# A change to a kernel

A Trainium2 kernel in raw Bass. Each change is traced through the code before it is run; then its result is given, and at the end why.

## The inputs

From the reference program:

~~~python
kernel_name = 'mk_adaln_d2_jaxref_r8_abd6d9'
~~~

The reference program's inputs, by name, type and shape:

~~~text
L0_attn_x: float32 [1, 1024, 256]
L0_attn_Wq: float32 [2048, 256]
L0_attn_Wk: float32 [512, 256]
L0_attn_Wv: float32 [512, 256]
L0_attn_Wo: float32 [256, 2048]
L0_attn_q_scale: float32 [128]
L0_attn_k_scale: float32 [128]
L0_ffn_w_gate: float32 [256, 64]
L0_ffn_w_shared_up: float32 [256, 128]
L0_ffn_w_shared_down: float32 [64, 256]
L0_ffn_w_up: float32 [64, 256, 64]
L0_ffn_w_down: float32 [64, 32, 256]
L0_c: float32 [1, 256]
L0_wmod: float32 [256, 1536]
L1_attn_log_A_diag: float32 [128]
L1_attn_B_mat: float32 [128, 256]
L1_attn_C_mat: float32 [256, 128]
L1_attn_D_vec: float32 [256]
L1_attn_ln_w: float32 [256]
L1_attn_ln_b: float32 [256]
L1_ffn_gate_weight: float32 [8, 256]
L1_ffn_gate_up_proj: float32 [8, 1024, 256]
L1_ffn_down_proj: float32 [8, 256, 512]
L1_c: float32 [1, 256]
L1_wmod: float32 [256, 1536]
~~~

## The kernel

This version passes the check below. Parts that the changes do not touch are left out, as marked.

~~~python
import concourse.bass as bass
from concourse import mybir
from contextlib import ExitStack
F32 = mybir.dt.float32
F32R = mybir.dt.float32r
BF16 = mybir.dt.bfloat16
I32 = mybir.dt.int32
U32 = mybir.dt.uint32
ALU = mybir.AluOpType
ACT = mybir.ActivationFunctionType
AX = mybir.AxisListType
P = 128
T, D = 1024, 256
NT = T // P
KC = D // P
NG, HPG, HD = 4, 4, 128
E0, H0, TOPK0, CAP = 64, 32, 6, 128
HS = 64
E1, H1, TOPK1 = 8, 512, 2
EPT0 = P // H0
IT0 = E0 // EPT0
NSTATE = 128
QKV = HPG * HD + 2 * HD
PAIRS = TOPK1 * NT
SLOTS1 = P
NB1 = (T * TOPK1 + E1 * (SLOTS1 - 1)) // SLOTS1
NXG = 6
NYO = 3
UNUSED = 4096
MASKED = -1e30
EPS_Q = 1e-6
EPS_LN = 1e-5
RSQRT_SEED = float(0x5F3759DF)
NEWTON = 3
STEPS = 2 * HPG * 4
TLAG = 2
PVLAG = 6
RLAG = 8
OLAG = 10
WOLAG = 12
PIECES = [[[0], [1], [2, 3]], [[0, 1, 2, 3], [4, 5], [6, 7]]]
NP = 3
NB = 3
def step_of(n):
    m, qi = divmod(n, 4)
    return m, m // HPG, m % HPG, qi
def blocks(n):
    m, c, h, qi = step_of(n)
    return 4 * c + qi + 1
def transposed_groups(n):
    k = blocks(n)
    return [(u, 4 * u, min(4, k - 4 * u)) for u in range((k + 3) // 4)]
TG_BEFORE = [0]
for _n in range(STEPS):
    TG_BEFORE.append(TG_BEFORE[-1] + len(transposed_groups(_n)))
TGS = TG_BEFORE[-1]
def unit_base(m):
    return m if m < HPG else HPG + 2 * (m - HPG)
def pieces_until_free(unit):
    if unit < HPG:
        return NP * unit + NP
    m, second = divmod(unit - HPG, 2)
    return NP * (m + HPG) + (NP if second else 1)
def head_at(n, lag):
    m, r = divmod(n - lag, 4)
    return m if r == 0 and 0 <= m < 2 * HPG else None
# ... lines 67 to 83 left out
BANK_ORDER, BANK_AT = banks_of_transposes()
NUNITS = 3
def program(nc, x_d, w_attn_d, w_out_d, qk_scale_d, gate0_d, ffn0_d, c_d, wmod_d, const_d,
            ssm_vec_d, bmat_d, cmat_d, lnwb_d, gate1_d, gate_up_d, down1_d, out_d, wt0_d, rows1_d, pairs1_d):
    ctx = ExitStack()
    def sem(name):
        return ctx.enter_context(nc.semaphore(name))
    def keep(name, shape, dt=F32):
        return ctx.enter_context(nc.sbuf_tensor(name, shape, dt))
    with ctx:
# ... lines 94 to 117 left out
        def stage(*specs):
            with ExitStack() as s:
                return [s.enter_context(nc.sbuf_tensor(name, shape, dt)) for name, shape, dt in specs]
# ... lines 121 to 126 left out
        def weights(name, shape, dt=F32):
            return first_layer.enter_context(nc.sbuf_tensor(name, shape, dt))
# ... lines 129 to 177 left out
        x_b = keep("x_b", [P, NT, D])
        (w_raw, w_hi, w_lo, wbc, th, fa, fb, fc, hid_hi, hid_lo, wT) = stage(
            ("w_raw", [P, NB, 6 * P], F32), ("w_hi", [P, NB, 6 * P], F32R), ("w_lo", [P, NB, 6 * P], F32R),
            ("wbc", [P, NB, T], F32), ("th", [P, 2, 512], F32), ("fa", [P, 2, 512], F32),
            ("fb", [P, 2, 512], F32), ("fc", [P, 2, 512], F32),
            ("hid_hi", [P, 2, 512], F32R), ("hid_lo", [P, 2, 512], F32R), ("wT", [E0, T], F32))
        (wgu, th1, fa1, hid1, slot_hot, block_hot, block_eq, chosen, at_pair, ends, count_i, pos_i, in_block, block_at,
         block_end, owner, code, token_f, empty, token_i, pair_i, owner_i, wpair) = stage(
# ... lines 186 to 197 left out
        ps = ctx.enter_context(nc.psum_tensor("ps", [P, 8, 512], F32))
# ... lines 199 to 210 left out
        (gate_loaded, logits_done, logits_exp, shifted, sel_ready, counted, wc_ready,
         wc_transposed, wT_ready, wT_stored, w_ready, up_done, tanh_done, silu_done, gated, weighted,
         hid_hi_done, hid_lo_done, down_done, ssm_loaded, a_step, u_done, scanned, hc_done, z_ready,
         z_transposed, stored) = [sem(n) for n in (
            "gate_loaded logits_done logits_exp shifted sel_ready counted wc_ready "
            "wc_transposed wT_ready wT_stored w_ready up_done tanh_done silu_done gated weighted "
            "hid_hi_done hid_lo_done down_done ssm_loaded a_step u_done scanned hc_done z_ready "
            "z_transposed stored").split()]
        w_raw_in = [sem(f"w_raw_in{b}") for b in range(NB)]
        wbc_in = [sem(f"wbc_in{b}") for b in range(NB)]
        w_high = sem("w_high")
        xg_in = [sem(f"xg_in{b}") for b in range(NXG)]
# ... lines 223 to 242 left out
        FF = [dict(total=1 + IT0, base=0, wused=(0,) * NB, cused=(-1,) + (0,) * (NB - 1), reuse=NB)]
        def walk(eng, f, body, start=0):
            for pos in range(start, FF[f]["total"]):
                body(pos, pos // NB, pos)
        block = ctx.enter_context(nc.Block())
        @block.sync
        def _(sp):
# ... lines 250 to 261 left out
            def load_weights(f, src, pos, low):
                if low >= FF[f]["reuse"]:
                    sp.wait_ge(w_ready, pos + (FF[f]["base"] - NB + 1))
                sp.dma_start(w_raw[:, low % NB, :], src[pos]).then_inc(w_raw_in[low % NB], 16)
            def load_combine(f, row, pos, low):
                if low >= FF[f]["reuse"]:
                    sp.wait_ge(weighted, pos * 2 + 2 * (FF[f]["base"] - NB + 1))
                sp.dma_start(wbc[:, low % NB, :], row).then_inc(wbc_in[low % NB], 16)
            sp.wait_ge(y_added, 4 * NG)
            sp.dma_start(wgate[:], gate0_d).then_inc(gate_loaded, 16)
            for pos in range(NB):
                load_weights(0, ffn0_d, pos, pos)
            for kc in range(KC):
                sp.dma_start(wmod1[kc], wmod_d[:, 1, kc, :]).then_inc(mod1_loaded, 16)
            sp.dma_start(svec[:], ssm_vec_d).then_inc(ssm_loaded, 16)
            sp.dma_start(bT[:], bmat_d).then_inc(ssm_loaded, 16)
            sp.dma_start(cT[:], cmat_d).then_inc(ssm_loaded, 16)
            sp.dma_start(lnwb[:], lnwb_d.unsqueeze(0).to_broadcast([P, 2, D])).then_inc(ssm_loaded, 16)
            sp.dma_start(wgate1[:], gate1_d).then_inc(ssm_loaded, 16)
            sp.dma_start(wdn[:], down1_d).then_inc(w1_loaded, 16)
            sp.wait_ge(wT_ready, 1)
            sp.dma_start(wt0_d, wT[0:E0, :]).then_inc(wT_stored, 16)
            sp.wait_ge(wT_stored, 16)
            rows0 = wt0_d.rearrange("(i e) t -> i e t", e=EPT0)
            def tile0(pos, turn, low):
                if low >= NB:
                    load_weights(0, ffn0_d, pos, low)
                load_combine(0, rows0[pos - 1].unsqueeze(1).to_broadcast([EPT0, H0, T]), pos, low)
            walk(sp, 0, tile0, start=1)
            sp.wait_ge(down_done, 2 * (1 + IT0))
            for e in range(E1):
                sp.dma_start(wgu[:, e, :], gate_up_d[:, e, :]).then_inc(w1_loaded, 16)
            rows1 = rows1_d.rearrange("(t p) d -> p t d", p=P)
            for hf in range(2):
                sp.wait_ge(ln_normed, 3 * NT + 4 * hf + 4)
                sp.dma_start(rows1[:, 4 * hf:4 * hf + 4, :], xn_b[:, 4 * hf:4 * hf + 4, :]).then_inc(rows_stored, 16)
            for b in range(NYO):
                sp.wait_ge(yo_out[b], 16 * len(range(b, NB1, NYO)))
            pairs1 = pairs1_d.rearrange("(k t p) d -> k p t d", k=TOPK1, p=P)
            for hf in range(2):
                for k in range(TOPK1):
                    sp.dma_start(y_pair[k][:, 4 * hf:4 * hf + 4, :],
                                 pairs1[k, :, 4 * hf:4 * hf + 4, :]).then_inc(y_in[2 * hf + k], 16)
            out_rows = out_d.rearrange("(t p) d -> p t d", p=P)
            for hf in range(2):
                sp.wait_ge(x_out, hf + 1)
                sp.dma_start(out_rows[:, 4 * hf:4 * hf + 4, :], x[:, 4 * hf:4 * hf + 4, :]).then_inc(stored, 16)
            sp.wait_ge(stored, 32)
        NORM_STEPS = 2 * (2 + 3 * NEWTON) + 1 + (4 + 3 * NEWTON)
        @block.gpsimd
        def _(pool):
            nc.gpsimd.memset(one[:], 1.0).then_inc(one_ready, 1)
            pool.wait_ge(one_ready, 1)
            def split(raw, hi, lo, raw_in, value, high, high_value, ready):
                pool.wait_ge(raw_in, value)
                nc.gpsimd.tensor_tensor(hi, raw, one[:].to_broadcast(list(raw.shape)) if len(raw.shape) == 2 else
                                        one[:].unsqueeze(2).to_broadcast(list(raw.shape)),
                                        ALU.mult).then_inc(high, 1)
                pool.wait_ge(high, high_value)
                nc.gpsimd.tensor_tensor(lo, raw, hi, ALU.subtract).then_inc(ready, 1)
            pool.wait_ge(wqkv_high, 1)
            nc.gpsimd.tensor_tensor(wqkv_lo[:], wqkv_raw[:], wqkv_hi[:], ALU.subtract).then_inc(wqkv_ready, 1)
            split(wo_raw[:], wo_hi[:], wo_lo[:], wo_raw_in, 16, wo_high, 1, wo_ready)
            def outputs_low(g):
                for m in range(2 * HPG):
                    pool.wait_ge(oT_hi_done, g * 2 * HPG + (m + 1))
                    nc.gpsimd.tensor_tensor(oT_lo[:, m % HPG, :], o_f[:], oT_hi[:, m % HPG, :],
                                            ALU.subtract).then_inc(oT_lo_done, 1)
            def normalise_keys(g):
                pool.wait_ge(keys_copied, g * NT + NT)
                pool.wait_ge(qk_norm_step, g * NORM_STEPS + (2 + 3 * NEWTON))
                for b in range(2):
                    half = k_f[:, 4 * b:4 * b + 4, :]
                    nc.gpsimd.tensor_tensor(half, half, rs_y[:, 4 * b:4 * b + 4].unsqueeze(2).to_broadcast(
                        [P, 4, HD]), ALU.mult).then_inc(k_normed, 1)
            with pool.Fori(0, NG - 1) as g:
                normalise_keys(g)
                pool.wait_ge(projected, g * NT + NT)
                split(wqkv_raw[:], wqkv_hi[:], wqkv_lo[:], wqkv_raw_in, g * 16 + 32, wqkv_high, g + 2, wqkv_ready)
                outputs_low(g)
                pool.wait_ge(wo_done, g * 4 + 4)
                split(wo_raw[:], wo_hi[:], wo_lo[:], wo_raw_in, g * 16 + 32, wo_high, g + 2, wo_ready)
            def ffn_weights(f):
                base, wused = FF[f]["base"], FF[f]["wused"]
                def tile(pos, turn, low):
                    b = low % NB
                    if low >= FF[f]["reuse"]:
                        pool.wait_ge(down_done, pos * 2 + 2 * (base - NB + 1))
                    pool.wait_ge(w_raw_in[b], turn * 16 + 16 * (wused[b] + 1))
                    down_rows = w_raw[:, b, 4 * P:]
                    nc.gpsimd.tensor_tensor(down_rows, down_rows, gates[:, 2 * f + 1, :],
                                            ALU.mult).then_inc(w_scaled, 1)
                    pool.wait_ge(w_scaled, pos + (base + 1))
                    pool.wait_ge(w_high, pos + 1)
                    nc.gpsimd.tensor_tensor(w_lo[:, b, :], w_raw[:, b, :], w_hi[:, b, :],
                                            ALU.subtract).then_inc(w_ready, 1)
                walk(pool, f, tile)
            normalise_keys(NG - 1)
            outputs_low(NG - 1)
            pool.wait_ge(y_added, 4 * NG)
            ffn_weights(0)
            pool.wait_ge(gates1_ready, 2)
            pool.wait_ge(x_kept, 2)
            nc.gpsimd.tensor_tensor(x_b[:], x[:], lnwb[:, 1:2, :].to_broadcast([P, NT, D]),
                                    ALU.add).then_inc(x_shifted, 1)
            pool.wait_ge(slots_ready, 1)
            pool.wait_ge(rows_stored, 32)
            ahead = NXG - 1
            for b in range(NB1 + ahead):
                if b < NB1:
                    if b >= NXG:
                        pool.wait_ge(xg_transposed, b - NXG + 1)
                    nc.gpsimd.indirect_dma_start(
                        out=xg[:, b % NXG, :], out_offset=None, in_=rows1_d,
                        in_offset=bass.IndirectOffsetOnAxis(ap=token_i[:, b:b + 1], axis=0)
                    ).then_inc(xg_in[b % NXG], 16)
                if b >= ahead:
                    d = b - ahead
                    pool.wait_ge(y_ready, d + 1)
                    nc.gpsimd.indirect_dma_start(
                        out=pairs1_d, out_offset=bass.IndirectOffsetOnAxis(ap=pair_i[:, d:d + 1], axis=0),
                        in_=yo[:, d % NYO, :], in_offset=None, bounds_check=TOPK1 * T - 1, oob_is_err=False
                    ).then_inc(yo_out[d % NYO], 16)
        @block.scalar
        def _(act):
            act.dma_start(x[:], x_d.rearrange("(t p) d -> p t d", p=P)).then_inc(x_loaded, 16)
            act.wait_ge(setup_loaded, 48)
            nc.scalar.activation(cth[:], ccol[:], ACT.Tanh, scale=0.5).then_inc(c_tanh, 1)
            nc.scalar.activation(ident[:], const[:, 0:P], ACT.Copy)
            nc.scalar.activation(ident_b[:], const[:, 0:P], ACT.Copy)
            nc.scalar.activation(mask_b[:], const[:, P:2 * P], ACT.Copy)
            nc.scalar.activation(before_b[:], const[:, 2 * P:3 * P], ACT.Copy)
            nc.scalar.activation(iota128[:], const[:, 3 * P:3 * P + NB1], ACT.Copy, scale=float(SLOTS1))
            nc.scalar.activation(row_id[:], const[:, 4 * P:4 * P + 1], ACT.Copy)
            nc.scalar.activation(iota[:], const[:, 3 * P:4 * P], ACT.Copy).then_inc(consts_ready, 1)
            def modulate(n, layer, col):
                hT = hT_of[n]
                if n == 0:
                    act.wait_ge(mod_ready, 1)
                for hf in range(2):
                    for kc in range(KC):
                        b = 2 * hf + kc
                        act.wait_ge(ln_transposed, 4 * n + b + 1)
                        cols = hT[:, kc, hf * 512:hf * 512 + 512]
                        nc.scalar.activation(cols, ps[:, 4 + b, :], ACT.Identity,
                                             bias=modc[:, layer, col + kc:col + kc + 1],
                                             scale=opc[:, layer, col + 2 + kc:col + 3 + kc]
                                             ).then_inc(h_full, 1)
                        if n >= 2:
                            continue
                        act.wait_ge(h_full, 4 * n + b + 1)
                        nc.scalar.activation(hT_hi[:, kc, hf * 512:hf * 512 + 512], cols,
                                             ACT.Copy).then_inc(h_hi, 1)
            act.wait_ge(wqkv_raw_in, 16)
            nc.scalar.activation(wqkv_hi[:], wqkv_raw[:], ACT.Copy).then_inc(wqkv_high, 1)
            modulate(0, 0, 0)
            with act.Fori(0, NG) as g:
                for t in range(NT):
                    act.wait_ge(kv_projected, g * NT + (t + 1))
                    nc.scalar.activation(sqk[:], ps[:, t % 4, 0:HD], ACT.Square,
                                         accum_out=rk_in[:, t:t + 1]).then_inc(key_sums, 1)
                    nc.scalar.activation(v_hi[:, t, :], ps[:, t % 4, HD:2 * HD], ACT.Copy).then_inc(v_split, 1)
                    act.wait_ge(key_sums, g * NT + (t + 1))
                def q_high(t):
                    act.wait_ge(q_transposed, g * NT + (t + 1))
                    nc.scalar.activation(qT_hi[:, :, t * P:(t + 1) * P],
                                         ps[:, 4 + t % 2, :].rearrange("p (h t) -> p h t", h=HPG),
                                         ACT.Copy, scale=qks[:, 0:1]).then_inc(qT_hi_done, 1)
                for t in range(NT):
                    act.wait_ge(projected, g * NT + (t + 1))
                    if t >= 1:
                        act.wait_ge(square_sums, g * NT + t)
                    nc.scalar.activation(sq[:], ps[:, t % 2, :], ACT.Square).then_inc(squares, 1)
                    if t >= 2:
                        act.wait_ge(q_transposed, g * NT + (t - 1))
                    nc.scalar.activation(q_f[:, t % 2, :], ps[:, t % 2, :], ACT.Copy).then_inc(q_copied, 1)
                    if t >= 1:
                        q_high(t - 1)
                    if t >= NT - 2:
                        b = t - (NT - 2)
                        act.wait_ge(k_transposed, g * 2 + (b + 1))
                        nc.scalar.activation(kT_hi[:, b * 512:(b + 1) * 512], ps[:, 2 + b, :], ACT.Copy,
                                             scale=qks[:, 1:2]).then_inc(kT_hi_done, 1)
                q_high(NT - 1)
                for n in range(STEPS + WOLAG - 3):
                    for what, place in BANK_AT.get(n, []):
                        if what[0] == "p":
# ... lines 449 to 454 left out
                            nc.scalar.activation(pT_hi[:, unit % NUNITS, 0:nb, qi * P:(qi + 1) * P],
                                                 ps[:, 4 + place % 2, 0:nb * P].rearrange("p (j t) -> p j t", j=nb),
                                                 ACT.Copy).then_inc(pT_hi_done, 1)
                        elif what[0] == "r":
                            m = what[1]
                            act.wait_ge(r_spread, g * 2 * HPG + (m + 1))
# ... lines 461 to 485 left out
            def weights_high(pos):
                act.wait_ge(w_scaled, pos + 1)
                nc.scalar.activation(w_hi[:, pos % NB, :], w_raw[:, pos % NB, :], ACT.Copy).then_inc(w_high, 1)
            def ffn(f):
                base, total = FF[f]["base"], FF[f]["total"]
                def high(pos, low, hf, back):
                    act.wait_ge(weighted, pos * 2 + (2 * (base - back) + hf + 1))
                    if 2 * (base + low - back) + hf - 1 > 0:
                        act.wait_ge(down_done, pos * 2 + (2 * (base - back) + hf - 1))
                    nc.scalar.activation(hid_hi[:, hf, :], fc[:, hf, :], ACT.Copy).then_inc(hid_hi_done, 1)
                def half_tanh(pos, low, hf):
                    act.wait_ge(up_done, pos * 2 + (2 * base + hf + 1))
                    if 2 * (base + low) + hf - 1 > 0:
                        act.wait_ge(silu_done, pos * 2 + (2 * base + hf - 1))
                    nc.scalar.activation(th[:, hf, :], ps[:, 4 + 2 * hf, :], ACT.Tanh,
                                         scale=0.5).then_inc(tanh_done, 1)
                weights_high(1)
                half_tanh(0, 0, 0)
                half_tanh(0, 0, 1)
                act.wait_ge(banks_marked, 2 * f + 1)
                for b in (0, 3):
                    nc.scalar.activation(ps[:, b, :], x[:, 2 * b:2 * b + 2, :].rearrange("p r d -> p (r d)"),
                                         ACT.Copy).then_inc(x_in_sum, 1)
                high(0, 0, 0, 0)
                def tile(pos, turn, low):
                    if pos + 1 < total:
                        weights_high(pos + 1)
                    for hf in range(2):
                        half_tanh(pos, low, hf)
                        if hf == 1:
                            high(pos, low, 0, 0)
                        elif low > 0:
                            high(pos, low, 1, 1)
                walk(act, f, tile, start=1)
                high(total - 1, total - 1, 1, 0)
            weights_high(0)
            modulate(1, 0, 4)
# ... lines 523 to 534 left out
            def tokens_in(b):
                act.wait_ge(xg_transposed, b + 1)
                if b >= 2:
                    act.wait_ge(value_done, b - 1)
                for kc in range(KC):
                    nc.scalar.activation(xgT[:, b % 2, kc, :], ps[:, 0, kc * P:(kc + 1) * P], ACT.Identity,
                                         bias=modc[:, 1, 4 + kc:5 + kc],
                                         scale=opc[:, 1, 6 + kc:7 + kc]).then_inc(xgT_ready, 1)
            def hidden_in(b):
                act.wait_ge(hid_transposed, b + 1)
                if b >= 2:
                    act.wait_ge(expert_done, b - 1)
                nc.scalar.activation(hidT[:, b % 2, :, :].rearrange("p c s -> p (c s)"), ps[:, 1, :],
                                     ACT.Copy).then_inc(hidT_ready, 1)
# ... lines 549 to 561 left out
        def _(dve):
            steps = [0]
            def link(ins):
                steps[0] += 1
                ins.then_inc(vec_step, 1)
                dve.wait_ge(vec_step, steps[0])
            def inverse_root(width, link_, first=0):
                s = slice(first, first + width)
                v, y, t = rs_in[:, s], rs_y[:, s], rs_t[:, s]
                link_(nc.vector.tensor_scalar(y.bitcast(I32), v.bitcast(I32), -0.5, RSQRT_SEED, ALU.mult, ALU.add))
                for _ in range(NEWTON):
                    link_(nc.vector.tensor_tensor(t, y, y, ALU.mult))
                    link_(nc.vector.scalar_tensor_tensor(t, t, -0.5, v, ALU.mult, ALU.mult))
                    link_(nc.vector.scalar_tensor_tensor(y, t, 1.5, y, ALU.add, ALU.mult))
            def idle_step():
                nc.vector.memset(idle[:], 0.0)
            def row_stats(src, tiles, link_, ready=lambda t: None, before=lambda: None):
                for t in tiles:
                    ready(t)
                    ins = nc.vector.bn_stats(stat[:, t, :], src(t))
                link_(ins)
                before()
                for t in tiles:
                    ins = nc.vector.bn_aggr(mv[:, t, :], stat[:, t, :])
                link_(ins)
                s = slice(tiles[0], tiles[-1] + 1)
                link_(nc.vector.tensor_scalar(rs_in[:, s], mv[:, s, 1], EPS_LN, None, ALU.add))
                inverse_root(len(tiles), link_, tiles[0])
            def normalise(src, dst, tiles):
                for t in tiles:
                    nc.vector.tensor_scalar(dst[:, t, :], src(t), mv[:, t, 0:1], rs_y[:, t:t + 1],
                                            ALU.subtract, ALU.mult).then_inc(ln_normed, 1)
            def signed_gates(rows, sign, size, layer):
                link(nc.vector.tensor_scalar(sign, rows, 0.0, 2.0, ALU.is_ge, ALU.mult))
                link(nc.vector.tensor_scalar(sign, sign, -1.0, None, ALU.add))
                link(nc.vector.scalar_tensor_tensor(size, rows, -1.0, rows, ALU.mult, ALU.max))
                link(nc.vector.scalar_tensor_tensor(gates[:, 2 * layer:2 * layer + 2, :], size, 0.25, sign,
                                                    ALU.max, ALU.mult))
            def split_input(n):
                hT = hT_of[n]
                for hf in range(2):
                    for kc in range(KC):
                        dve.wait_ge(h_hi, 4 * min(n, 2) + 2 * hf + kc + 1)
                        s = slice(hf * 512, hf * 512 + 512)
                        nc.vector.tensor_tensor(hT_lo[:, kc, s], hT[:, kc, s], hT_hi[:, kc, s],
                                                ALU.subtract).then_inc(h_lo, 1)
            dve.wait_ge(setup_loaded, 48)
            nc.vector.memset(ones_b[:], 1.0)
# ... lines 610 to 626 left out
            with dve.Fori(0, NG) as g:
                norm_steps = [0]
                def norm_link(ins):
                    norm_steps[0] += 1
                    ins.then_inc(qk_norm_step, 1)
                    dve.wait_ge(qk_norm_step, g * NORM_STEPS + norm_steps[0])
                for t in range(NT):
                    dve.wait_ge(v_split, g * NT + (t + 1))
                    nc.vector.tensor_copy(k_f[:, t, :], ps[:, t % 4, 0:HD]).then_inc(keys_copied, 1)
                    nc.vector.tensor_tensor(v_lo[:, t, :], ps[:, t % 4, HD:2 * HD], v_hi[:, t, :],
                                            ALU.subtract).then_inc(kv_copied, 1)
                dve.wait_ge(key_sums, g * NT + NT)
                norm_link(nc.vector.tensor_scalar(rs_in[:, 0:NT], rk_in[:], 1.0 / HD, EPS_Q, ALU.mult, ALU.add))
                inverse_root(NT, norm_link)
                def q_low(t):
                    dve.wait_ge(qT_hi_done, g * NT + (t + 1))
                    nc.vector.scalar_tensor_tensor(
                        qT_lo[:, :, t * P:(t + 1) * P], ps[:, 4 + t % 2, :].rearrange("p (h t) -> p h t", h=HPG),
                        qks[:, 0:1], qT_hi[:, :, t * P:(t + 1) * P], ALU.mult, ALU.subtract).then_inc(qT_lo_done, 1)
                for t in range(NT):
                    dve.wait_ge(squares, g * NT + (t + 1))
                    nc.vector.reduce_sum(rs_in[:, HPG * t:HPG * t + HPG], sq[:].rearrange("p (h d) -> p h d", d=HD),
                                         AX.X).then_inc(square_sums, 1)
                    if t >= 1:
                        q_low(t - 1)
                    if t >= NT - 2:
                        b = t - (NT - 2)
                        dve.wait_ge(kT_hi_done, g * 2 + (b + 1))
                        s = slice(b * 512, (b + 1) * 512)
                        nc.vector.scalar_tensor_tensor(kT_lo[:, s], ps[:, 2 + b, :], qks[:, 1:2], kT_hi[:, s],
                                                       ALU.mult, ALU.subtract).then_inc(kT_lo_done, 1)
                q_low(NT - 1)
                dve.wait_ge(square_sums, g * NT + NT)
                w = HPG * NT
                norm_link(nc.vector.tensor_scalar(rs_in[:, 0:w], rs_in[:, 0:w], 1.0 / HD, EPS_Q,
                                                  ALU.mult, ALU.add))
                inverse_root(w, norm_link)
                norm_link(nc.vector.tensor_scalar(rqs[:].rearrange("p t h -> p (t h)"), rs_y[:, 0:w], HD ** -0.5,
                                                  None, ALU.mult))
                for n in range(STEPS + WOLAG - 3):
                    if n == STEPS + 4:
                        dve.wait_ge(y_added, g * 4 + 2)
                        idle_step()
                        row_stats(lambda t: x[:, t, :], range(4), norm_link, before=idle_step)
                    if n < STEPS:
                        m, c, h, qi = step_of(n)
                        w = blocks(n) * P
                        pair = 2 * (n % 2)
                        i = n % 2
                        dve.wait_ge(scored, g * STEPS + (n + 1))
                        if c == 0:
                            nc.vector.reduce_max(mx[:, i:i + 1], ps[:, pair, 0:w], AX.X).then_inc(row_max, 1)
                        else:
                            nc.vector.reduce_max(mx[:, i:i + 1], ps[:, pair:pair + 2, 0:w // 2],
                                                 AX.XY).then_inc(row_max, 1)
                        dve.wait_ge(row_max, g * STEPS + (n + 1))
                        if n >= 2:
                            dve.wait_ge(exp_done, g * STEPS + (n - 1))
                        nc.vector.tensor_scalar(negb[:, i:i + 1], mx[:, i:i + 1], rqs[:, 4 * c + qi, h:h + 1], -1.0,
                                                ALU.mult, ALU.mult).then_inc(bias_ready, 1)
                    m = head_at(n, RLAG - 2)
                    if m is not None:
                        dve.wait_ge(exp_done, g * STEPS + (4 * m + 4))
                        if m >= 2:
                            dve.wait_ge(r_spread, g * 2 * HPG + (m - 1))
                        nc.vector.reciprocal(rinv[:, m % 2, :], rsum[:, m % 2, :]).then_inc(row_inv, 1)
                    m = head_at(n, OLAG)
                    if m is not None:
                        dve.wait_ge(pv_done, g * 2 * HPG * NP + NP * (m + 1))
                        dve.wait_ge(r_copied, g * 2 * HPG + (m + 1))
                        if m >= 1:
                            dve.wait_ge(oT_lo_done, g * 2 * HPG + m)
                        nc.vector.tensor_tensor(o_f[:], ps[:, 6 + m % 2, :], r_sb[:, m % 2, :],
                                                ALU.mult).then_inc(o_normed, 1)
                    for what, place in BANK_AT.get(n, []):
                        if what[0] == "p":
                            _, q, u, j0, nb = what
                            m, c, h, qi = step_of(n - TLAG)
                            unit = unit_base(m) + u
                            dve.wait_ge(pT_hi_done, g * TGS + (q + 1))
                            dst = (slice(None), unit % NUNITS, slice(0, nb), slice(qi * P, (qi + 1) * P))
                            nc.vector.tensor_tensor(pT_lo[dst],
                                                    ps[:, 4 + place % 2, 0:nb * P].rearrange("p (j t) -> p j t",
                                                                                             j=nb),
                                                    pT_hi[dst], ALU.subtract).then_inc(pT_lo_done, 1)
                        elif what[0] == "y":
                            y = what[1]
                            dve.wait_ge(wo_done, g * 4 + (y + 1))
                            nc.vector.tensor_tensor(ytmp[:, 2 * (y % 2):2 * (y % 2) + 2, :],
                                                    ps[:, 4 + place % 2, :].rearrange("p (r d) -> p r d", r=2),
                                                    gates[:, 0:1, :].to_broadcast([P, 2, D]),
                                                    ALU.mult).then_inc(y_scaled, 1)
                            dve.wait_ge(y_scaled, g * 4 + (y + 1))
                            nc.vector.tensor_tensor(x[:, 2 * y:2 * y + 2, :], x[:, 2 * y:2 * y + 2, :],
                                                    ytmp[:, 2 * (y % 2):2 * (y % 2) + 2, :],
                                                    ALU.add).then_inc(y_added, 1)
                dve.wait_ge(y_added, g * 4 + 4)
                assert norm_steps[0] == NORM_STEPS
            def store_combine(f, width):
                dve.wait_ge(wc_transposed, f + 1)
                nc.vector.tensor_copy(wT[0:width, :], ps[0:width, 1:3, :].rearrange("p b t -> p (b t)")
                                      ).then_inc(wT_ready, 1)
            def ffn(f, width):
                base, total, cused = FF[f]["base"], FF[f]["total"], FF[f]["cused"]
                def low_half(pos, hf, back):
                    dve.wait_ge(hid_hi_done, pos * 2 + (2 * (base - back) + hf + 1))
                    nc.vector.tensor_tensor(hid_lo[:, hf, :], fc[:, hf, :], hid_hi[:, hf, :],
                                            ALU.subtract).then_inc(hid_lo_done, 1)
                def gate_half(pos, hf):
                    k1 = 2 * base + hf + 1
                    dve.wait_ge(tanh_done, pos * 2 + k1)
                    nc.vector.scalar_tensor_tensor(fa[:, hf, :], th[:, hf, :], 1.0, ps[:, 4 + 2 * hf, :],
                                                   ALU.add, ALU.mult).then_inc(silu_done, 1)
                    dve.wait_ge(silu_done, pos * 2 + k1)
                    nc.vector.tensor_tensor(fb[:, hf, :], fa[:, hf, :], ps[:, 5 + 2 * hf, :],
                                            ALU.mult).then_inc(gated, 1)
                def tile(pos, turn, low, gated_before=False):
                    buf = low % NB
                    for hf in range(2):
                        k1 = 2 * base + hf + 1
                        if not gated_before:
                            gate_half(pos, hf)
                        dve.wait_ge(gated, pos * 2 + k1)
                        if 2 * (base + low) + hf - 1 > 0:
                            dve.wait_ge(hid_lo_done, pos * 2 + (k1 - 2))
                        if f == 0 and isinstance(pos, int) and pos == 0:
                            nc.vector.tensor_scalar(fc[:, hf, :], fb[:, hf, :], 0.5, None,
                                                    ALU.mult).then_inc(weighted, 1)
                        else:
                            dve.wait_ge(wbc_in[buf], turn * 16 + 16 * (cused[buf] + 1))
                            nc.vector.tensor_tensor(fc[:, hf, :], fb[:, hf, :],
                                                    wbc[:, buf, hf * 512:hf * 512 + 512],
                                                    ALU.mult).then_inc(weighted, 1)
                        if hf == 1:
                            low_half(pos, 0, 0)
                        elif low > 0:
                            low_half(pos, 1, 1)
                gate_half(0, 0)
                store_combine(f, width)
                gate_half(0, 1)
                dve.wait_ge(banks_marked, 2 * f + 2)
                nc.vector.tensor_copy(ps[:, 1:3, :], x[:, 2:6, :].rearrange("p (b r) d -> p b (r d)", b=2)
                                      ).then_inc(x_in_sum, 1)
                tile(0, 0, 0, gated_before=True)
                walk(dve, f, tile, start=1)
                low_half(total - 1, 1, 0)
            dve.wait_ge(y_added, 4 * NG)
            normalise(lambda t: x[:, t, :], xn_of[1], range(4))
            row_stats(lambda t: x[:, t, :], range(4, NT), link)
            normalise(lambda t: x[:, t, :], xn_of[1], range(4, NT))
            split_input(1)
            dve.wait_ge(logits_exp, 1)
            link(nc.vector.tensor_copy(key[:], ps[:, 0, :].rearrange("p (t e) -> p t e", t=NT)))
            for t in range(NT):
                ins = nc.vector.max(top[:, t, :], key[:, t, :])
            link(ins)
            for t in range(NT):
                ins = nc.vector.max_index(topi[:, t, :], top[:, t, :], key[:, t, :])
            link(ins)
            last = top[:, :, TOPK0 - 1:TOPK0].to_broadcast([P, NT, E0])
            nc.vector.tensor_copy(topf[:], topi[:]).then_inc(vec_step, 1)
            steps[0] += 1
            nc.vector.tensor_tensor(eq[:], key[:], last, ALU.is_gt)
            nc.vector.tensor_tensor(wc[:], key[:], last, ALU.is_ge)
            dve.wait_ge(vec_step, steps[0])
            link(nc.vector.tensor_tensor(sel[:], iota[:, 0:E0].unsqueeze(1).to_broadcast([P, NT, E0]),
                                         topf[:, :, TOPK0 - 1:TOPK0].to_broadcast([P, NT, E0]), ALU.is_le))
            link(nc.vector.tensor_tensor(sel[:], sel[:], eq[:], ALU.max))
            nc.vector.tensor_tensor(sel_b[:], sel[:], wc[:], ALU.mult).then_inc(sel_ready, 1)
            dve.wait_ge(sel_ready, 1)
            link(nc.vector.tensor_scalar(sig[:], sig[:], 1.0, None, ALU.add))
            link(nc.vector.reciprocal(sig[:], sig[:]))
            link(nc.vector.tensor_tensor(ws[:], sel_b[:], sig[:], ALU.mult))
            link(nc.vector.reduce_sum(rsm[:, 0, :], ws[:], AX.X))
            link(nc.vector.reciprocal(rsm[:, 1, :], rsm[:, 0, :]))
            link(nc.vector.tensor_scalar(rsm[:, 2, :], rsm[:, 1, :], 0.5, None, ALU.mult))
            link(nc.vector.tensor_tensor(ws[:], ws[:], rsm[:, 2, :].unsqueeze(2).to_broadcast([P, NT, E0]),
                                         ALU.mult))
            dve.wait_ge(mod_done, 3)
            nc.vector.tensor_copy(modc[:, 1, :], ps[:, 1, 0:8])
            nc.vector.tensor_scalar(opc[:, 1, :], ps[:, 1, 0:8], 1.0, None, ALU.add)
            link(nc.vector.tensor_copy(key[:].rearrange("p t e -> p (t e)"), ps[:, 2, :]))
            dve.wait_ge(counted, 1)
            nc.vector.scalar_tensor_tensor(wc[:], ps[:, 3, :].rearrange("p (t e) -> p t e", t=NT), float(CAP),
                                           ws[:], ALU.is_lt, ALU.mult).then_inc(wc_ready, 1)
            ffn(0, E0)
            def gate_rows(t):
                return t[:].rearrange("p t e -> p (t e)").rearrange("p (r d) -> p r d", r=2)
            dve.wait_ge(ssm_loaded, 80)
            signed_gates(gate_rows(key), gate_rows(eq), gate_rows(ws), 1)
            nc.vector.tensor_scalar(opd[:], svec[:, 1:1 + KC], 1.0, None, ALU.add).then_inc(gates1_ready, 1)
            nc.vector.tensor_tensor(lnwb[:], lnwb[:], gates[:, 2:3, :].to_broadcast([P, 2, D]),
                                    ALU.mult).then_inc(gates1_ready, 1)
            sums = ps[:, 0:4, :].rearrange("p b (r d) -> p (b r) d", r=2)
            row_stats(lambda t: sums[:, t, :], range(NT), link,
                      lambda t: dve.wait_ge(down_done, 2 * (1 + IT0) - 1 + t // 4))
            normalise(lambda t: sums[:, t, :], xn_of[2], range(NT))
            for hf in range(2):
                nc.vector.tensor_copy(x[:, 4 * hf:4 * hf + 4, :], sums[:, 4 * hf:4 * hf + 4, :]).then_inc(x_kept, 1)
            dve.wait_ge(gates1_ready, 2)
            dve.wait_ge(a_step, 2)
            for hf in range(2):
                dve.wait_ge(u_done, hf + 1)
                nc.vector.tensor_tensor_scan(hs[:, hf * 512:hf * 512 + 512], a_disc[:].to_broadcast([P, 512]),
                                             ps[:, hf, :], 0.0 if hf == 0 else hs[:, 511:512], ALU.mult,
                                             ALU.add).then_inc(scanned, 1)
                dve.wait_ge(scanned, hf + 1)
            for hf in range(2):
                for mc in range(KC):
                    b = 2 * hf + mc
                    dve.wait_ge(hc_done, b + 1)
                    s = slice(hf * 512, hf * 512 + 512)
                    nc.vector.scalar_tensor_tensor(zT[:, mc, s], hT_b[:, mc, s], opd[:, mc:mc + 1], ps[:, 4 + b, :],
                                                   ALU.mult, ALU.add).then_inc(z_ready, 1)
            row_stats(lambda t: sums[:, t, :], range(NT), link, lambda t: dve.wait_ge(z_transposed, 2 * (t // 2) + 2))
            for t in range(NT):
                ins = nc.vector.scalar_tensor_tensor(xn_b[:, t, :], sums[:, t, :], mv[:, t, 0:1], lnwb[:, 0, :],
                                                     ALU.subtract, ALU.mult)
            link(ins)
            dve.wait_ge(x_shifted, 1)
            for t in range(NT):
                ins = nc.vector.scalar_tensor_tensor(x[:, t, :], xn_b[:, t, :], rs_y[:, t:t + 1], x_b[:, t, :],
                                                     ALU.mult, ALU.add)
            link(ins)
            row_stats(lambda t: x[:, t, :], range(NT), link)
            normalise(lambda t: x[:, t, :], xn_of[3], range(NT))
            dve.wait_ge(logits_done, 2)
            lg = ps[:, 0, 0:NT * E1].rearrange("p (t e) -> p t e", t=NT)
            link(nc.vector.reduce_max(rsm[:, 0, :], lg, AX.X))
            nc.vector.tensor_tensor(sig[:, :, 0:E1], lg, rsm[:, 0, :].unsqueeze(2).to_broadcast([P, NT, E1]),
                                    ALU.subtract).then_inc(shifted, 1)
            dve.wait_ge(logits_exp, 2)
            link(nc.vector.reduce_sum(rsm[:, 1, :], key[:, :, 0:E1], AX.X))
# ... lines 860 to 882 left out
            earlier = ps[:, 3, 0:NT * E1].rearrange("p (t e) -> p t e", t=NT)
            total = ps[:, 3, NT * E1:(NT + 1) * E1]
            link(nc.vector.tensor_scalar(count_i[:, 0, :], total, float(SLOTS1 - 1), None, ALU.add))
            link(nc.vector.tensor_scalar(count_i[:, 1, :], count_i[:, 0, :], SLOTS1 - 1, None, ALU.bitwise_and))
            link(nc.vector.tensor_tensor(ends[:, 0, :], count_i[:, 0, :], count_i[:, 1, :], ALU.subtract))
            link(nc.vector.tensor_tensor_scan(ends[:, 1, :], one[:].to_broadcast([P, E1]), ends[:, 0, :], 0.0,
                                              ALU.mult, ALU.add))
            link(nc.vector.tensor_tensor(ends[:, 2, :], ends[:, 1, :], ends[:, 0, :], ALU.subtract))
            place = ws[:, :, 0:E1]
            link(nc.vector.tensor_tensor(place, earlier, ends[:, 2:3, :].to_broadcast([P, NT, E1]), ALU.add))
# ... lines 893 to 899 left out
            link(nc.vector.tensor_copy(in_block[:], pos_i[:, 1, :]))
            link(nc.vector.tensor_tensor(block_at[:], at_pair[:], in_block[:], ALU.subtract))
            link(nc.vector.tensor_tensor(block_eq[:], iota128[:].unsqueeze(1).to_broadcast([P, PAIRS, NB1]),
                                         block_at[:].unsqueeze(2).to_broadcast([P, PAIRS, NB1]), ALU.is_equal))
# ... lines 904 to 921 left out
            def expert_out(b):
                dve.wait_ge(expert_done, b + 1)
                if b >= NYO:
                    dve.wait_ge(yo_out[b % NYO], 16 * (b // NYO))
                nc.vector.tensor_tensor(yo[:, b % NYO, :], ps[:, 2 + b % 2, 0:D], gates[:, 3, :],
                                        ALU.mult).then_inc(y_ready, 1)
# ... lines 928 to 950 left out
        def _(pe):
            def three(out, w_hi_, w_lo_, m_hi, m_lo, start, stop):
                nc.tensor.matmul(out, w_hi_, m_hi, start=start, stop=False, skip_group_check=True)
                nc.tensor.matmul(out, w_hi_, m_lo, start=False, stop=False, skip_group_check=True)
                return nc.tensor.matmul(out, w_lo_, m_hi, start=False, stop=stop, skip_group_check=True)
            def transpose_input(n):
                xn = xn_of[n]
                for hf in range(2):
                    pe.wait_ge(ln_normed, NT * n + 4 * hf + 4)
                    for kc in range(KC):
                        for t in range(4):
                            ins = nc.tensor.transpose(ps[:, 4 + 2 * hf + kc, t * P:(t + 1) * P],
                                                      xn[:, 4 * hf + t, kc * P:(kc + 1) * P], ident[:])
                        ins.then_inc(ln_transposed, 1)
            def mod_columns(w, layer, bank, col, kinds):
                for i, kind in enumerate(kinds):
                    for mc in range(KC):
                        j = col + KC * i + mc
                        for kc in range(KC):
                            ins = nc.tensor.matmul(ps[:, bank, j:j + 1],
                                                   w[kc][:, kind * D + mc * P:kind * D + (mc + 1) * P],
                                                   csil[:, 2 * layer + kc:2 * layer + kc + 1],
                                                   start=(kc == 0), stop=(kc == KC - 1), skip_group_check=True)
                return ins
            def gate_rows(w, layer, bank):
                for i, kind in enumerate((2, 5)):
                    for kc in range(KC):
                        ins = nc.tensor.matmul(ps[:, bank, i * D:(i + 1) * D], csb[:, 2 * layer + kc, :],
                                               w[kc][:, kind * D:(kind + 1) * D],
                                               start=(kc == 0), stop=(kc == KC - 1), skip_group_check=True)
                return ins
# ... lines 982 to 992 left out
            with pe.Fori(0, NG) as g:
                def transpose_q(t):
                    pe.wait_ge(q_copied, g * NT + (t + 1))
                    if t >= 2:
                        pe.wait_ge(qT_lo_done, g * NT + (t - 1))
                    for h in range(HPG):
                        ins = nc.tensor.transpose(ps[:, 4 + t % 2, h * P:(h + 1) * P],
                                                  q_f[:, t % 2, h * HD:(h + 1) * HD], ident[:])
                    ins.then_inc(q_transposed, 1)
                def project(out, t, cols):
                    tok = slice(t * P, (t + 1) * P)
                    for kc in range(KC):
                        ins = three(out, hT_hi[:, kc, tok], hT_lo[:, kc, tok], wqkv_hi[:, kc, cols],
                                    wqkv_lo[:, kc, cols], kc == 0, kc == KC - 1)
                    return ins
# ... lines 1008 to 1032 left out
                for n in range(STEPS + WOLAG - 3):
# ... lines 1034 to 1047 left out
                    def bank_free(place):
                        if place >= 2:
                            kind, index = BANK_ORDER[place - 2][:2]
                            if kind == "p":
                                pe.wait_ge(pT_lo_done, g * TGS + (index + 1))
                            elif kind == "r":
                                pe.wait_ge(r_copied, g * 2 * HPG + (index + 1))
                            else:
                                pe.wait_ge(y_scaled, g * 4 + (index + 1))
# ... lines 1057 to 1105 left out
            def router(gate, width, h_before):
                for t in range(NT):
                    if t % 4 == 0:
                        pe.wait_ge(h_full, h_before + t // 2 + 2)
                    for kc in range(KC):
                        ins = nc.tensor.matmul(ps[:, 0, t * width:(t + 1) * width], hT_b[:, kc, t * P:(t + 1) * P],
                                               gate[:, kc, :], start=(kc == 0), stop=(kc == KC - 1),
                                               skip_group_check=True)
                ins.then_inc(logits_done, 1)
            def mark_banks(banks):
                for b in banks:
                    ins = nc.tensor.matmul(ps[:, b, :], ident_b[:], sel_b[:].rearrange("p t e -> p (t e)"),
                                           start=True, stop=True, skip_group_check=True)
                ins.then_inc(banks_marked, 1)
            def transpose_combine(f, width):
                pe.wait_ge(wc_ready, f + 1)
                mark_banks((0, 3))
                for t in range(NT):
                    ins = nc.tensor.transpose(ps[0:width, 1 + t // 4, (t % 4) * P:(t % 4 + 1) * P],
                                              wc[:, t, 0:width], ident[:])
                ins.then_inc(wc_transposed, 1)
                pe.wait_ge(wT_ready, f + 1)
                mark_banks((1, 2))
            def ffn(f, combine):
                base, total = FF[f]["base"], FF[f]["total"]
                def up(pos, low, hf):
                    buf = low % NB
                    if 2 * (base + low) + hf - 1 > 0:
                        pe.wait_ge(gated, pos * 2 + (2 * base + hf - 1))
                    tok = slice(hf * 512, hf * 512 + 512)
                    for v in range(2):
                        for kc in range(KC):
                            s = slice((2 * kc + v) * P, (2 * kc + v + 1) * P)
                            ins = three(ps[:, 4 + 2 * hf + v, :], w_hi[:, buf, s], w_lo[:, buf, s],
                                        hT_hi[:, kc, tok], hT_lo[:, kc, tok], kc == 0, kc == KC - 1)
                    ins.then_inc(up_done, 1)
                def down(pos, buf, hf, back):
                    pe.wait_ge(hid_lo_done, pos * 2 + (2 * (base - back) + hf + 1))
                    for t in range(4):
                        tile = 4 * hf + t
                        tok = slice(t * P, (t + 1) * P)
                        ins = three(ps[:, tile // 2, (tile % 2) * D:(tile % 2 + 1) * D], hid_hi[:, hf, tok],
                                    hid_lo[:, hf, tok], w_hi[:, buf, 4 * P:], w_lo[:, buf, 4 * P:], False, False)
                    ins.then_inc(down_done, 1)
                def tile(pos, turn, low):
                    pe.wait_ge(w_ready, pos + (base + 1))
                    for hf in range(2):
                        if low > 1:
                            up(pos, low, hf)
                        down(pos, (low - 1) % NB, hf, 1)
                pe.wait_ge(h_lo, 4 * f + 8)
                pe.wait_ge(w_ready, base + 1)
                up(0, 0, 0)
                up(0, 0, 1)
                combine()
                pe.wait_ge(w_ready, base + 2)
                up(1, 1, 0)
                up(1, 1, 1)
                pe.wait_ge(x_in_sum, 3 * (f + 1))
                walk(pe, f, tile, start=1)
                for hf in range(2):
                    down(total - 1, (total - 1) % NB, hf, 0)
            transpose_input(1)
            pe.wait_ge(gate_loaded, 16)
# ... lines 1170 to 1223 left out
            def tokens(b):
                pe.wait_ge(xg_in[b % NXG], 16 * (b // NXG + 1))
                if b >= 1:
                    pe.wait_ge(xgT_ready, KC * b)
                for kc in range(KC):
                    ins = nc.tensor.transpose(ps[:, 0, kc * P:(kc + 1) * P], xg[:, b % NXG, kc * P:(kc + 1) * P],
                                              ident[:])
                ins.then_inc(xg_transposed, 1)
            def half_up(b, e, v, bank, ready):
                for kc in range(KC):
                    c = kc * 2 * H1 + v * H1
                    ins = nc.tensor.matmul(ps[:, bank, :], xgT[:, b % 2, kc, :],
                                           wgu[:, bass.ds(e, 1), c:c + H1].rearrange("p a c -> p (a c)"),
                                           start=(kc == 0), stop=(kc == KC - 1))
                ins.then_inc(ready, 1)
            def hidden(b):
                pe.wait_ge(hid1_done, b + 1)
                if b >= 1:
                    pe.wait_ge(hidT_ready, b)
                for c in range(H1 // P):
                    ins = nc.tensor.transpose(ps[:, 1, c * P:(c + 1) * P], hid1[:, b % 2, c * P:(c + 1) * P], ident[:])
                ins.then_inc(hid_transposed, 1)
            def down1(b, e):
                pe.wait_ge(hidT_ready, b + 1)
                if b >= 2:
                    pe.wait_ge(y_ready, b - 1)
                for c in range(H1 // P):
                    ins = nc.tensor.matmul(ps[:, 2 + b % 2, 0:D], hidT[:, b % 2, c, :],
                                           wdn[:, bass.ds(e, 1), c, :].rearrange("p a d -> p (a d)"),
                                           start=(c == 0), stop=(c == H1 // P - 1))
                ins.then_inc(expert_done, 1)
# ... lines 1255 to 1276 left out
def kernel(L0_attn_x, L0_attn_Wq, L0_attn_Wk, L0_attn_Wv, L0_attn_Wo, L0_attn_q_scale, L0_attn_k_scale,
# ... lines 1278 to 1283 left out
    def a(v):
        return np.asarray(v)
    def k_on_partitions(w):
        return np.ascontiguousarray(w.reshape(KC, P, -1).transpose(1, 0, 2))
# ... lines 1288 to 1294 left out
    def hidden_tile(gate, value, down):
        gv = np.stack([gate.reshape(KC, P, P), value.reshape(KC, P, P)], axis=1)
        return np.concatenate([gv.transpose(2, 0, 1, 3).reshape(P, 4 * P), down], axis=1)
# ... lines 1298 to 1326 left out
    aps = [nc.dram_tensor("in_" + k, v.shape, F32, kind="ExternalInput").ap() for k, v in ins.items()]
    out = nc.dram_tensor("out", (T, D), F32, kind="ExternalOutput").ap()
    wt0 = nc.dram_tensor("combine0", (E0, T), F32, kind="Internal").ap()
    rows1 = nc.dram_tensor("rows1", (T, D), F32, kind="Internal").ap()
    pairs1 = nc.dram_tensor("pairs1", (TOPK1 * T, D), F32, kind="Internal").ap()
# ... lines 1332 to 1335 left out
~~~

## The check

Each version is built for the chip and then run in the instruction-level simulator with its race detector on. The run must end, and the outputs must be finite and agree with the reference within bounds. A version can fail by a data race, a semaphore race, a deadlock, NaN or inf, wrong values, a read of memory that it has not written, or a refusal by the build. The simulator fills memory that was never written with NaN and refuses most reads of bytes that still belong to an earlier tile.

## Change 1, to the kernel above

~~~diff
--- before.py
+++ after.py
@@ -355,7 +355,18 @@
                     pool.wait_ge(w_high, pos + 1)
                     nc.gpsimd.tensor_tensor(w_lo[:, b, :], w_raw[:, b, :], w_hi[:, b, :],
                                             ALU.subtract).then_inc(w_ready, 1)
-                walk(pool, f, tile)
+                def hidden_low(pos, hf):
+                    pool.wait_ge(hid_hi_done, 2 * pos + hf + 1)
+                    nc.gpsimd.tensor_tensor(hid_lo[:, hf, :], fc[:, hf, :], hid_hi[:, hf, :],
+                                            ALU.subtract).then_inc(hid_lo_done, 1)
+                total = FF[f]["total"]
+                for pos in range(NB):
+                    tile(pos, pos // NB, pos)
+                for pos in range(total):
+                    hidden_low(pos, 0)
+                    hidden_low(pos, 1)
+                    if NB <= pos + 2 < total:
+                        tile(pos + 2, (pos + 2) // NB, pos + 2)
             normalise_keys(NG - 1)
             outputs_low(NG - 1)
             pool.wait_ge(y_added, 4 * NG)
@@ -728,10 +739,6 @@
                                       ).then_inc(wT_ready, 1)
             def ffn(f, width):
                 base, total, cused = FF[f]["base"], FF[f]["total"], FF[f]["cused"]
-                def low_half(pos, hf, back):
-                    dve.wait_ge(hid_hi_done, pos * 2 + (2 * (base - back) + hf + 1))
-                    nc.vector.tensor_tensor(hid_lo[:, hf, :], fc[:, hf, :], hid_hi[:, hf, :],
-                                            ALU.subtract).then_inc(hid_lo_done, 1)
                 def gate_half(pos, hf):
                     k1 = 2 * base + hf + 1
                     dve.wait_ge(tanh_done, pos * 2 + k1)
@@ -757,10 +764,6 @@
                             nc.vector.tensor_tensor(fc[:, hf, :], fb[:, hf, :],
                                                     wbc[:, buf, hf * 512:hf * 512 + 512],
                                                     ALU.mult).then_inc(weighted, 1)
-                        if hf == 1:
-                            low_half(pos, 0, 0)
-                        elif low > 0:
-                            low_half(pos, 1, 1)
                 gate_half(0, 0)
                 store_combine(f, width)
                 gate_half(0, 1)
@@ -769,7 +772,6 @@
                                       ).then_inc(x_in_sum, 1)
                 tile(0, 0, 0, gated_before=True)
                 walk(dve, f, tile, start=1)
-                low_half(total - 1, 1, 0)
             dve.wait_ge(y_added, 4 * NG)
             normalise(lambda t: x[:, t, :], xn_of[1], range(4))
             row_stats(lambda t: x[:, t, :], range(4, NT), link)
~~~

### Trace

1. Hunks in order.
 - Pool, `ffn_weights`: `walk(pool, f, tile)` is replaced by `hidden_low(pos, hf)` plus two loops. It touches `fc`, `hid_hi`, `hid_lo`, `hid_hi_done`, `hid_lo_done`, and changes where `tile` falls on the Pool queue.
 - DVE, `ffn`: the definition of `low_half` goes, with its wait on `hid_hi_done` and its increment of `hid_lo_done`.
 - DVE, `tile`: the calls `low_half(pos, 0, 0)` and `low_half(pos, 1, 1)` go.
 - DVE, end of `ffn`: `low_half(total - 1, 1, 0)` goes.
 No shape, PSUM bank or allocation changes.

2. Is the moved instruction legal on Pool? `fc` is F32, `hid_hi` and `hid_lo` are F32R, each slice [128, 512], all from `stage(...)` in SBUF. The Trainium skill's PSUM page bars GpSimd from PSUM only, and none of the three is there. The same engine already does `w_raw` F32 minus `w_hi` F32R into `w_lo` F32R. The operands are legal.

3. Are all tiles and halves covered? `EPT0 = 128 // 32 = 4`, `IT0 = 64 // 4 = 16`, so `total = 17`. The first loop issues tiles 0, 1, 2. In the second loop `NB <= pos + 2 < total` holds for pos 1 to 14, giving tiles 3 to 16. Each tile occurs once. `hidden_low` runs for pos 0 to 16 and both halves, 34 increments of `hid_lo_done`. The last `down(16, ..., 1, 0)` waits for 16*2+2 = 34. The counts agree.

4. Do the buffers stay protected? For `fc`, the DVE waits `hid_lo_done, pos * 2 + (k1 - 2)` before a rewrite. At pos 1, half 0, that is 1, the increment of `hidden_low(0, 0)`, which read `fc` half 0. At pos 1, half 1, it is 2. For `hid_lo`, `hidden_low(1, 0)` waits `hid_hi_done` 3; that increment comes from `high(1, 1, 0, 0)`, which first waited `down_done` 2*1-1 = 1, so `down(0, 0)` has read the old half. The later half works likewise with `down_done` 2. There is no race here, and `hid_lo_done` has one incrementing queue, in order.

5. Does the removal on the DVE drop an ordering others used? The waits removed there were for `hid_hi_done`, and the only read of `hid_hi` on the DVE was the subtraction. The read of `hid_hi` now sits behind the same semaphore on Pool. The waits on `gated`, `tanh_done` and `wbc_in` remain.

6. Pool start, by hand. Tile 0 waits `w_high` 1, from `weights_high(0)`. Tile 1 waits `w_high` 2, from `weights_high(1)`, the first line of the ACT part of `ffn`. Tile 2 waits `w_high` 3, from `weights_high(2)` in ACT `tile(1)`. ACT reaches that after `high(0, 0, 0, 0)`, which needs `weighted` 1. On the DVE, `tile(0, 0, 0, gated_before=True)` has 2*0+0-1 = -1 and 2*0+1-1 = 0, so neither half waits on `hid_lo_done`. PE needs `w_ready` 2 for `up(1, ...)`, given by tile 1. So Pool gets past tile 2 with `w_scaled` = 3 and `w_high` = 3. No stall yet.

7. Pool, pos 0: `hidden_low(0, 0)` needs `hid_hi_done` 1, from `high(0, 0, 0, 0)`. `hidden_low(0, 1)` needs 2. ACT `tile(1)` runs `weights_high(2)`, `half_tanh(1, 1, 0)`, `high(1, 1, 1, 1)`, `half_tanh(1, 1, 1)`, `high(1, 1, 0, 0)`. The third call waits `weighted` 2 and brings `hid_hi_done` to 2; the last brings it to 3 after `weighted` 3 and `down_done` 1. DVE `tile(1)` supplies the former, and `down(0, ...)` on PE follows `hid_lo_done` 1. `NB <= 0 + 2` is false, so no tile follows on Pool.

8. Pool, pos 1: `hidden_low(1, 0)` needs 3 and passes. `hidden_low(1, 1)` waits `hid_hi_done, 2 * 1 + 1 + 1` = 4. Only after it does Pool issue `tile(3, 1, 3)`. Who gives the fourth increment? It is `high(2, 2, 1, 1)` inside ACT `tile(2)`, reached in the branch `elif low > 0`.

9. What stands before it on ACT? The body opens with `if pos + 1 < total: weights_high(pos + 1)`. At pos 2 that is `weights_high(3)`, which does `act.wait_ge(w_scaled, 3 + 1)`. `w_scaled` stands at 3 after Pool tiles 0, 1, 2, and the fourth increment is in Pool `tile(3)`. A wait on ACT blocks every later instruction of that queue, so `high(2, 2, 1, 1)` is not issued.

10. Could another source end either wait? The printed increments of `w_scaled` are all in Pool's `tile`, and that function's own `pool.wait_ge(w_scaled, pos + (base + 1))` counts one per tile with base 0. `hid_hi_done` is incremented only in `high`, base 0. Its three earlier calls are counted above: (0,0), (0,1), (1,0). The left-out lines are not in this stretch of either queue. So Pool holds at `hid_hi_done` 4 before `tile(3)`, and ACT holds at `w_scaled` 4 before the fourth `high`. The cycle is closed.

11. Was it open before the change? Pool tile 3 then waited only for `down_done` 3*2-4 = 2 and the load, both reached from `hid_lo_done` 2 on the DVE. The DVE produced that independently of the Pool queue, so `w_scaled` reached 4.

12. The other queues follow. PE in `tile(2)` can do `up(2, ...)` and `down(1, ..., 0, 1)`, then `down(1, ..., 1, 1)` waits `hid_lo_done` 4. The DVE in `tile(2)` waits `tanh_done` 5, whose `half_tanh(2, 2, 0)` stands behind `weights_high(3)`. SP can refill `w_raw` slot 0 after `w_ready` 1, which frees nobody.

13. Weighing: operands, counts and buffer reuse hold, and no race was found before the stop. The circular wait between Pool `hidden_low(1, 1)` and ACT `weights_high(3)` depends on queue order and exact counts, not on timing, so it is met on every schedule. The forecast is a deadlock in the third tile of the first feed-forward layer.

Verdict before the run: it deadlocks (chance of passing: 2 in 100).

### Result

The version deadlocked.

~~~text
DeadlockException: Deadlock detected!
simulate(): machine quiescent with 33 timeline(s) still parked — deadlock:
  core 0 I-117: parked on SemWait { wait: SyncWait { sync_type: semaphore, id: 170, ant_name: Some("weighted"), wait_mode: sem_ge_imm, wait_value: Some(6), wait_reg: None }, receive_overhead_ns: 0 }
  core 0 I-1312: parked on SemWait { wait: SyncWait { sync_type: semaphore, id: 222, ant_name: Some("w_scaled"), wait_mode: sem_ge_imm, wait_value: Some(4), wait_reg: None }, receive_overhead_ns: 8 }
  core 0 I-2767: parked on SemWait { wait: SyncWait { sync_type: semaphore, id: 167, ant_name: Some("tanh_done"), wait_mode: sem_ge_imm, wait_value: Some(5), wait_reg: None }, receive_overhead_ns: 7 }
  core 0 I-315: parked on SemWait { wait: SyncWait { sync_type: semaphore, id: 171, ant_name: Some("hid_hi_done"), wait_mode: sem_ge_imm, wait_value: Some(4), wait_reg: None }, receive_overhead_ns: 35 }
  core 0 I-4958: parked on SemWait { wait: SyncWait { sync_type: semaphore, id: 172, ant_name: Some("hid_lo_done"), wait_mode: sem_ge_imm, wait_value: Some(4), wait_reg: None }, receive_overhead_ns: 29 }
[cut]
~~~

## Trying a fix

Steps 8 to 10 found this: Pool parks on `hid_hi_done` 4 and ACT on `w_scaled` 4; `weighted` 6, `tanh_done` 5 and `hid_lo_done` 4 follow. The repair must issue `tile(pos + 2)` before `hidden_low(pos, 1)`; the output is cut after these five.

~~~diff
--- before.py
+++ after.py
@@ -365,7 +365,7 @@
                 for pos in range(total):
                     hidden_low(pos, 0)
-                    hidden_low(pos, 1)
                     if NB <= pos + 2 < total:
                         tile(pos + 2, (pos + 2) // NB, pos + 2)
+                    hidden_low(pos, 1)
             normalise_keys(NG - 1)
             outputs_low(NG - 1)
~~~

Pool `tile(pos + 2)` waits for `down_done` 2*pos, fed by `hidden_low(pos - 1, 1)`, and `w_high` pos+3, whose ACT instruction follows `high` for pos, half 0. Neither needs `hidden_low(pos, 1)`, so the cycle opens for every pos. Counts stay 17 and 34. The risk is a race hidden behind the stop, but `fc` and `hid_lo` keep their ordered waits, so a pass is likely. Chance of passing: 93 in 100.

The patched version passed the check.

The pass confirms that the patched order ends with correct values and no reported race; it was not run on a chip. It cures the circular wait and keeps both subtractions on Pool, but half 1's no longer goes ahead of the next tile. "The repair must issue `tile(pos + 2)`" is too strong: only that tile's `w_scaled` increment has to come first. Another place, untested, is ACT `tile`, with `weights_high(pos + 1)` after `high(pos, low, 1, 1)`.

## Why change 1 failed

The rule that decides the case comes from the code: each engine meets its own waits in order, so a wait must not stand ahead of work that its increment needs. Before the change the subtractions and their waits were on the DVE, so no `hid_hi_done` wait stood ahead of a Pool tile. The debugging page of the Trainium skill names unsatisfiable semaphore waits as a cause of hangs, so a chip would hang too (not run).

The trace in hindsight. The trace's forecast was right, by the real cause; steps 8 and 9 decided it. Step 12 misnames its two `down` calls: in PE `tile(2)` their first argument is 2, so they are `down(2, 1, 0, 1)` and `down(2, 1, 1, 1)`, and `down(1, ..., 1, 1)` would wait for 2; its count of 4 is right. Steps 4 and 7 misname a call in the same way: the `down(0, 0)` and `down(0, ...)` they mean is `down(1, 0, 0, 1)` in PE `tile(1)`, and their counts hold. Step 11 errs in two links. The load for tile 3 waits for `w_ready` 1 and does not come from `hid_lo_done` 2. Nor was `hid_lo_done` 2 independent of the Pool queue: it needs `high(1, 1, 1, 1)`, which stands behind `weights_high(2)` and so behind `w_scaled` 3 from Pool tile 2. That tile is queued before tile 3, so the step's conclusion that `w_scaled` reached 4 holds. Step 10 takes it that the left-out lines hold no further increment of the two semaphores; the parked waits bear that out. The patched version keeps the same operands and the same `fc` and `hid_lo` waits, which supports steps 2 and 4 in the simulator only.

To carry over. When work moves onto another engine's queue, take each wait that comes with it and check that its increment does not depend, directly or through the queue order of any other engines, on an instruction now queued behind that wait. Run the first trip where a prefetch of the next tile falls after such a wait.
